# A change to a kernel

A Trainium2 kernel in raw Bass. Each change is traced through the code before it is run; then its result is given, and at the end why.

## The inputs

From the reference program:

~~~python
kernel_name = 'mk_gnn_ffn_d1_gnn_r8_3f4dca'
~~~

The reference program's inputs, by name, type and shape:

~~~text
x: float32 [6250, 256]
src: int32 [100000]
dst: int32 [100000]
L0_gnn_W: float32 [4, 256, 64]
L0_gnn_attn: float32 [4, 128]
L0_gnn_W_out: float32 [256, 256]
L0_ffn_router_w: float32 [8, 256]
L0_ffn_w1: float32 [8, 256, 256]
L0_ffn_b1: float32 [8, 256]
L0_ffn_w2: float32 [8, 256, 256]
L0_ffn_b2: float32 [8, 256]
~~~

## The kernel

This version passes the check below. Parts that the changes do not touch are left out, as marked.

~~~python
from contextlib import ExitStack
import concourse.bass as bass
from concourse import mybir
F32 = mybir.dt.float32
F32R = mybir.dt.float32r
BF16 = mybir.dt.bfloat16
I32 = mybir.dt.int32
U32 = mybir.dt.uint32
ALU = mybir.AluOpType
ACT = mybir.ActivationFunctionType
AX = mybir.AxisListType.X
ENG = mybir.EngineType
P = 128
BIG = 1.0e30
EPS = 1e-5
Q = 125
BT = 16
def gnn_ffn_kernel(nc, x, src, dst, W, attn, W_out, rw, w1, b1, w2, b2, out):
    N, D = x.shape
    E = src.shape[0]
    H, _, DH = W.shape
    NE = rw.shape[0]
    KC = D // P
    HW = DH + 1
    ROW = H * HW
    WIDE = ROW + H
    NB = N // Q
    CH = 800
    NCH = E // CH
    assert NB * Q == N and NCH * CH == E and NCH <= P and NB <= P
    TILES = (E + (P - 1) * NB) // P
    NBAT = -(-max(TILES, (E + P * NB) // P) // BT)
    NTS = NBAT * BT
    G = -(-(NTS + 1) // P)
    GT = G * P
    QUADS = BT // 4
    RING = 3
    AB = 3
    ZW = BT * H
    OHQ = 4
    GB = 3
    GROUPS = -(-NB // GB)
    size = lambda g: min(GB, NB - g * GB)
    parts = lambda g: [range(0, 2)] + ([range(2, 3)] if size(g) == 3 else [])
    START = 8
    PER = 3 * BT
    most = (E + P * NB) // P
    def tiles_of(g):
        nb = min(NB, (g + 1) * GB)
        return NTS if nb == NB else most * nb // NB
    def internal(name, shape, dt=F32):
        return nc.dram_tensor(name, shape, dt, kind="Internal").ap()
    table = internal("table", (N, ROW))
    dstP = internal("dstP", (E + 131, 1), I32)
    srcP = internal("srcP", (E + P, 1), I32)
    flag_d = internal("flag_d", (GT, P + 1))
    relb_d = internal("relb_d", (GT, P), BF16)
    mask_d = internal("mask_d", (4, GT))
    tab_d = internal("tab_d", (5, GT), I32)
    with ExitStack() as ctx:
        def sb(name, shape, dt=F32):
            return ctx.enter_context(nc.sbuf_tensor(name, shape, dt))
        ident = sb("ident", [P, P])
        wout_sb = sb("wout_sb", [P, KC, D])
        w1h, w1l = (sb(n, [P, NE, KC, D], F32R) for n in ("w1h", "w1l"))
        w2_sb = sb("w2_sb", [P, NE, KC, D])
        b1_sb = sb("b1_sb", [P, NE, KC])
        b2_sb = sb("b2_sb", [NE, D])
        rwh, rwl = (sb(n, [P, KC, NE], F32R) for n in ("rwh", "rwl"))
        eps_sb = sb("eps_sb", [P, 1])
        acc = sb("acc", [P, NB, ROW])
        srcE = sb("srcE", [P, GT], I32)
        relE = sb("relE", [P, GT], BF16)
        d3 = sb("d3", [P, NB * H * 3], BF16)
        rotI = sb("rotI", [1, GROUPS, 4], I32)
        iotaR = sb("iotaR", [P, P])
        pid = sb("pid", [P, 1])
        zc = sb("zc", [P, 1])
        kmask = sb("kmask", [ZW, 2, BT])
        sel = sb("sel", [ZW, H])
        selT = sb("selT", [H, ZW])
        with ExitStack() as st:
            def s1(name, shape, dt=F32):
                return st.enter_context(nc.sbuf_tensor(name, shape, dt))
            def sem(name):
                return st.enter_context(nc.semaphore("p_" + name))
            bank = [st.enter_context(nc.psum_tensor(f"bank{i}", [P, 512], F32)) for i in range(8)]
            xall = acc[:, :, 0:D]
            wraw = s1("wraw", [P, KC, H, DH])
            att1 = s1("att1", [1, H * 2 * DH])
            warm = s1("warm", [P, 1])
            wprod = s1("wprod", [P, KC, H, DH])
            wcat = s1("wcat", [P, KC, WIDE])
            rwr = s1("rwr", [NE, D])
            CUT = [0, 10, 22, 36, NB]
            NCK = len(CUT) - 1
            HB = 20
            RS = HB // 2
            stat = s1("stat", [P, NB, 6])
            var = s1("var", [P, NB])
            sd = s1("sd", [P, NB])
# ... lines 102 to 158 left out
            SPLIT = 112
            def load_x(eng, c):
                b0, b1_ = CUT[c], CUT[c + 1]
                eng.dma_start(xall[0:SPLIT, b0:b1_, :], xv[0:SPLIT, b0:b1_, :]).then_inc(ld_x[c], 16)
                eng.dma_start(xall[SPLIT:Q, b0:b1_, :], xv[SPLIT:Q, b0:b1_, :]).then_inc(ld_x[c], 16)
            SRCAT, RELAT, ROOT = 40, 46, [7, 19, 27]
            with nc.Block() as block:
# ... lines 166 to 229 left out
                def _(dve):
                    v = nc.vector
                    n_dv = [0]
                    def link(ins):
                        n_dv[0] += 1
                        ins.then_inc(dv, 1)
                        dve.wait_ge(dv, n_dv[0])
# ... lines 237 to 242 left out
                    v.tensor_scalar(diag1[:, :], ident[0:NCH, 0:NCH], firstF[:, 0:1], None, ALU.mult).then_inc(d1, 1)
                    idv = ident[0:ZW, 0:ZW]
                    v.tensor_reduce(kmask[:, 0, :], idv.rearrange("p (k h) -> p k h", h=H), AX, ALU.add).then_inc(sel_ok, 1)
                    v.tensor_reduce(kmask[:, 1, :], idv.rearrange("p (k h) -> p k h", h=H), AX, ALU.add).then_inc(sel_ok, 1)
# ... lines 247 to 254 left out
                    def sums(c):
                        dve.wait_ge(ld_x[c], 32)
                        for b in range(CUT[c], CUT[c + 1]):
                            v.bn_stats(stat[0:Q, b, :], xall[0:Q, b, :]).then_inc(bn_ok, 1)
                    def variance(c):
                        dve.wait_ge(bn_ok, CUT[c + 1])
                        v_, s_ = var[0:Q, CUT[c]:CUT[c + 1]], stat[0:Q, CUT[c]:CUT[c + 1], :]
                        v.tensor_tensor(s_[:, :, 2], s_[:, :, 2], s_[:, :, 5], ALU.add).then_inc(dv, 1)
                        n_dv[0] += 1
                        link(v.tensor_tensor(v_, s_[:, :, 1], s_[:, :, 4], ALU.subtract))
                        link(v.scalar_tensor_tensor(v_, v_, 0.25, v_, ALU.mult, ALU.mult))
                        v.scalar_tensor_tensor(v_, s_[:, :, 2], 1.0 / D, v_, ALU.mult, ALU.add).then_inc(sd_in, 1)
                    def norm(c):
                        dve.wait_ge(sd_out, c + 1)
                        b0, b1_ = CUT[c], CUT[c + 1]
                        v.reciprocal(rstd[0:Q, b0:b1_], sd[0:Q, b0:b1_]).then_inc(rs_ok, 1)
# ... lines 271 to 378 left out
                    def two_banks(a, o_lo, o_hi, wait, n, done):
                        dve.wait_ge(wait, n)
                        v.tensor_copy(o_lo, a[0]).then_inc(done, 1)
                        v.tensor_copy(o_hi, a[1]).then_inc(done, 1)
# ... lines 383 to 414 left out
                def _(pe):
                    T = nc.tensor
# ... lines 417 to 420 left out
                    def turn(b):
                        if b in CUT:
                            pe.wait_ge(ld_x[CUT.index(b)], 32)
                        if b >= 2:
                            pe.wait_ge(trc, b - 1)
                        for k in range(KC):
                            t = T.transpose(bank[b % 2][:, k * Q:(k + 1) * Q], xall[0:Q, b, k * P:(k + 1) * P], ident[0:Q, 0:Q])
                        t.then_inc(tr, 1)
                    def product(b):
                        pe.wait_ge(trc, b + 1)
                        if b >= 3:
                            pe.wait_ge(prc, b - 2)
                            pe.wait_ge(dN_ok, b - 2)
                        for k in range(KC):
                            m = T.matmul(bank[2 + b % 3][0:Q, 0:WIDE], xnT[:, b % 2, k, :], wcat[:, k, :], start=k == 0, stop=k == KC - 1)
                        m.then_inc(pr, 1)
                    def turns(a, n, done):
                        for g in range(G):
                            t = T.transpose(bank[6 + g // 4][0:n, g % 4 * P:(g % 4 + 1) * P], a[:, g, :], ident[:])
                        t.then_inc(done, 1)
# ... lines 441 to 473 left out
                def _(act):
                    A = nc.scalar
                    act.dma_start(att1[:, :], attn.rearrange("(o h) d -> o (h d)", o=1)).then_inc(ld_a, 16)
                    for h in range(H):
                        act.dma_start(wraw[:, :, h, :], W[h].rearrange("(k p) d -> p k d", p=P)).then_inc(ld_w, 16)
                    act.dma_start(rwr[:, :], rw).then_inc(ld_r, 16)
                    act.wait_ge(setup, 15)
                    A.activation(warm[:, :], eps_sb[:, :], ACT.Sqrt, bias=zc[:, 0:1]).then_inc(warm_ok, 1)
                    act.wait_ge(ld_w, 16 * H)
                    for k in range(KC):
                        A.copy(wcat[:, k, 0:ROW].rearrange("p (h w) -> p h w", h=H)[:, :, 0:DH], wraw[:, k]).then_inc(wc_ok, 1)
                    def root(c):
                        b0, b1_ = CUT[c], CUT[c + 1]
                        act.wait_ge(sd_in, c + 1)
                        A.activation(sd[0:Q, b0:b1_], var[0:Q, b0:b1_], ACT.Sqrt, bias=eps_sb[0:Q, 0:1]).then_inc(sd_out, 1)
                    def copy_t(b):
                        act.wait_ge(tr, b + 1)
                        if b >= 2:
                            act.wait_ge(pr, b - 1)
                        A.copy(xnT[:, b % 2].rearrange("p k n -> p (k n)"), bank[b % 2][:, 0:KC * Q]).then_inc(trc, 1)
                    def copy_h(b):
                        act.wait_ge(pr, b + 1)
                        m = b // 2
                        if m >= RS and b % 2 == 0:
                            act.wait_ge(row_st[m % RS], 32 * (m // RS))
                        if b in CUT:
                            act.wait_ge(rs_ok, CUT.index(b) + 1)
                        A.mul(hrow[0:Q, b % HB, :], bank[2 + b % 3][0:Q, 0:ROW], rstd[0:Q, b:b + 1]).then_inc(prc, 1)
                        A.mul(dN[0:Q, b, :], bank[2 + b % 3][0:Q, ROW:WIDE], rstd[0:Q, b:b + 1]).then_inc(dN_ok, 1)
                    copy_t(0)
                    for b in range(NB):
                        if b + 1 < NB:
                            copy_t(b + 1)
                        if b == 0:
                            root(0)
                        copy_h(b)
                        if b in ROOT:
                            root(ROOT.index(b) + 1)
        with ExitStack() as st:
            def s2(name, shape, dt=F32):
                return st.enter_context(nc.sbuf_tensor(name, shape, dt))
            def sem(name):
                return st.enter_context(nc.semaphore("e_" + name))
            agg_ps = st.enter_context(nc.psum_tensor("agg_ps", [P, AB, 512], F32))
            aggf = agg_ps[:, :, :].rearrange("p b c -> p (b c)")
            kbank, hb0, hb1, ob0, ob1 = (st.enter_context(nc.psum_tensor(n, [P, 512], F32))
                                                for n in ("kbank", "hb0", "hb1", "ob0", "ob1"))
            hbank = [hb0, hb1]
            eT_ps = kbank[0:ZW, 0:P]
            X_ps = kbank[0:H, P:P + 2 * BT].rearrange("p (s k) -> p s k", s=2)
            C_ps = kbank[0:ZW, P + 32:P + 64].rearrange("p (s k) -> p s k", s=2)
            rT_ps = kbank[:, 192:192 + ZW]
            D_ps = kbank[:, 0:3 * ZW]
            alpha_ps = kbank[:, 256:256 + ZW]
            iota_ps = kbank[:, 320:320 + P]
            sc_ps = kbank[:, 480:480 + H]
            rings = [s2(f"ring{r}", [P, BT, ROW]) for r in range(RING)]
            gathered = [sem(f"gathered{r}") for r in range(RING)]
            ring4 = [a[:, :, :].rearrange("p k (h w) -> p k h w", h=H) for a in rings]
            oh = s2("oh", [P, OHQ, 4, P])
            OT = s2("OT", [P, BT * P], BF16)
            flags = s2("flags", [ZW, 2, P + 1])
            masks = s2("masks", [H, 2, 4, BT + 1])
            tabs = s2("tabs", [1, 3, 5, BT], I32)
            dsum, eC, arg = (s2(n, [P, ZW]) for n in ("dsum", "eC", "arg"))
            FR = s2("FR", [ZW, 2 * P])
            Xm = s2("Xm", [ZW, 2, BT])
            EX = s2("EX", [H, 2, 2, BT + 1])
            CC = s2("CC", [H, 2, BT])
            tt_ = s2("tt_", [H, 1])
            DG = s2("DG", [H, H])
            ohF = s2("ohF", [H, P])
            CB = s2("CB", [ZW, 2])
            rho = s2("rho", [ZW, P])
            f2, r2 = FR[:, 0:P], FR[:, P:2 * P]
            scA = s2("scA", [P, H])
            sc = s2("sc", [P, H])
            y = s2("y", [P, 2, GB, D])
            xn = s2("xn", [P, GB, D])
            oT = s2("oT", [P, 2, KC, Q])
            cT = oT[0:NE, :, :, :].rearrange("p b k c -> p (b k c)")[:, 0:GB * Q]
            EVEN = GB * Q + GB * Q % 2
            xTh = s2("xTh", [P, 2, KC, EVEN], F32R)
            xTl = s2("xTl", [P, 2, KC, EVEN], F32R)
            hT = s2("hT", [P, 2, KC, GB * Q])
            den = s2("den", [P, GB, H])
            rden = s2("rden", [P, GB, H])
            stat = s2("stat4", [P, GB, 6])
            mv = s2("mv4", [P, GB, 2])
            sd = s2("sd4", [P, GB])
            rstd = s2("rstd4", [P, GB])
            lg = s2("lg", [P, GB, NE])
            top = s2("top", [P, GB, 8])
            topi = s2("topi", [P, GB, 8], U32)
            topf = s2("topf", [P, GB, 2])
            ex = s2("ex", [P, GB, NE + 2])
            dif = s2("dif", [P, GB, NE + 2])
            sm, rsm, psm, rps = (s2(n, [P, GB]) for n in ("sm", "rsm", "psm", "rps"))
            pr = s2("pr4", [P, GB, 2])
            wt = s2("wt", [P, GB, 2])
            cmb = s2("cmb", [P, 2, GB, NE])
            cmb2 = s2("cmb2", [P, GB, NE])
            S = {n: sem(n) for n in (
                "lk init am zr otc D e eT x1m X CC CBp rho rT arg sc al oh msg rs agg ev "
                "w1c w1l on tt oc pj x1 va sq xk tu uh ul rt lgc dif exr cm ct cc yb yd yi h1 gl y2 ya st tops").split()}
            W1AT = 33
            w1raw = acc[:, W1AT:, :].rearrange("p b c -> p (b c)")[:, 0:NE * KC * D].rearrange("p (e k n) -> p e k n", e=NE, k=KC)
            assert (NB - 1 - W1AT) * ROW >= NE * KC * D
            ld_w1, ld_ffn = sem("ld_w1"), sem("ld_ffn")
            fld = [sem(f"fld{r}") for r in range(RING)]
            x_ld = [sem(f"x_ld{u}") for u in range(2)]
            y_st = [sem(f"y_st{u}") for u in range(2)]
            WHY = "worked out on the chip from a block number that is at most NB - 1"
            def loads(eng, ap, top_):
                return nc.values_load_multi_w_load_instructions(ap, engines=[eng], min_val=0, max_val=top_,
                                                                skip_runtime_bounds_check_because=WHY)[1]
            FETCHED = 16 * 4
            fetched = lambda b: FETCHED * (b // RING + 1)
            HC = lambda g, e, f: 2 * NE * g + 2 * e + f + 1
            YC = lambda g, e, i: NE * GB * g + size(g) * e + i + 1
            TC = lambda g, part: 2 * g + part + 1
            NC_ = lambda g: GB * g + size(g)
            bytes_of = lambda g: 16 * (GB * (g // 2) + size(g))
            LAST = START + 3 * GROUPS
            def place(it):
                return ((it - START) // 3, (it - START) % 3 * BT) if it >= START - 3 else (None, 0)
            with nc.Block() as block:
                @block.sync
                def _(sp):
                    def fetch(b):
                        t0 = b * BT
                        r = b % RING
                        if b >= 1:
                            sp.wait_ge(S["D"], b)
                        if b >= 2:
                            sp.wait_ge(S["rho"], b - 1)
                        if b >= 3:
                            sp.wait_ge(S["agg"], BT * (b - 2))
                            sp.wait_ge(S["ev"], BT * (b - 2) - 1)
                            if b > 3:
                                sp.wait_ge(S["rs"], b - 3)
                        sp.dma_start(OT[:, :], relb_d[t0:t0 + BT, :].rearrange("t e -> (t e)").partition_broadcast(P)).then_inc(fld[r], 16)
                        sp.dma_start(flags[:, b % 2, :], flag_d[t0:t0 + BT, :].unsqueeze(1).to_broadcast([BT, H, P + 1])).then_inc(fld[r], 16)
                        sp.dma_start(masks[:, b % 2], mask_d[:, t0:t0 + BT + 1].partition_broadcast(H)).then_inc(fld[r], 16)
                        sp.dma_start(tabs[0:1, b % 3], tab_d[:, t0:t0 + BT].unsqueeze(0)).then_inc(fld[r], 16)
                    def load_x(g):
                        u = g % 2
                        if g >= 2:
                            sp.wait_ge(y_st[u], bytes_of(g - 2))
                        rows_ = loads(ENG.SP, rotI[0:1, g, :], (NB - 1) * Q)
                        for i in range(size(g)):
                            sp.dma_start(y[0:Q, u, i, :], x[bass.ds(rows_[i], Q), :]).then_inc(x_ld[u], 16)
                    def store_y(g):
                        u = g % 2
                        sp.wait_ge(S["ya"], YC(g, NE - 1, size(g) - 1))
                        rows_ = loads(ENG.SP, rotI[0:1, g, :], (NB - 1) * Q)
                        for i in range(size(g)):
                            sp.dma_start(out[bass.ds(rows_[i], Q), :], y[0:Q, u, i, :]).then_inc(y_st[u], 16)
                    fetch(0)
                    for it in range(-1, LAST):
                        if it + 2 < NBAT:
                            fetch(it + 2)
                        if it == -1:
# ... lines 637 to 654 left out
                def _(pool):
                    for b in range(NBAT):
                        for k in range(BT):
                            if b >= RING and k % 4 == 0:
                                pool.wait_ge(S["agg"], BT * (b - RING) + k + 4)
                            t = b * BT + k
                            pool.indirect_dma_start(out=rings[b % RING][:, k, :], out_offset=None, in_=table[:, :],
                                                    in_offset=bass.IndirectOffsetOnAxis(ap=srcE[:, t:t + 1], axis=0)).then_inc(gathered[b % RING], 16)
                @block.vector
                def _(dve):
                    v = nc.vector
                    n_lk = [0]
                    def link(ins):
                        n_lk[0] += 1
                        ins.then_inc(S["lk"], 1)
                        dve.wait_ge(S["lk"], n_lk[0])
                    def pair_(one, two):
                        n_lk[0] += 2
                        one.then_inc(S["lk"], 1)
                        two.then_inc(S["lk"], 1)
                        dve.wait_ge(S["lk"], n_lk[0])
                    def transposed_onehot(b):
                        dve.wait_ge(fld[b % RING], fetched(b))
                        v.tensor_scalar(OT[:, :], OT[:, :], pid[:, 0:1], None, ALU.is_equal).then_inc(S["otc"], 1)
                    def onehot(b, q):
                        free = BT * b + 4 * q - 4 * OHQ + 4
                        if free > 0:
                            dve.wait_ge(S["agg"], free)
                        t0 = b * BT + 4 * q
                        v.tensor_tensor(oh[:, (4 * b + q) % OHQ], iota_ps.unsqueeze(1).to_broadcast([P, 4, P]),
                                        relE[:, t0:t0 + 4].unsqueeze(2).to_broadcast([P, 4, P]), ALU.is_equal).then_inc(S["oh"], 1)
                    def front(b):
                        dve.wait_ge(S["D"], b + 1)
                        link(v.tensor_reduce(dsum[:, :], D_ps.rearrange("p (c s) -> p c s", s=3), AX, ALU.add))
                        dve.wait_ge(gathered[b % RING], 16 * BT * (b // RING + 1))
                        zv = dsum[:, :].rearrange("p (k h) -> p k h", h=H)
                        link(v.tensor_tensor(zv, ring4[b % RING][:, :, :, DH], zv, ALU.add))
                        v.scalar_tensor_tensor(eC[:, :], dsum[:, :], 0.2, dsum[:, :], ALU.mult, ALU.max).then_inc(S["e"], 1)
                    def inside(b):
                        kf, kr = flags[:, b % 2, 0:P], flags[:, b % 2, 1:P + 1]
                        dve.wait_ge(S["eT"], b + 1)
                        pair_(v.tensor_tensor_scan(FR[:, 0:P], kf, eT_ps, -BIG, ALU.add, ALU.max),
                              v.tensor_tensor_scan(FR[:, 2 * P - 1:P - 1:-1], kr[:, ::-1], eT_ps[:, ::-1], -BIG, ALU.add, ALU.max))
                        v.tensor_tensor(Xm[:, :, :], FR[:, P - 1:P + 1].unsqueeze(2).to_broadcast([ZW, 2, BT]), kmask[:, :, :],
                                        ALU.mult).then_inc(S["x1m"], 1)
                    def across(b):
                        m, cur = masks[:, b % 2], EX[:, b % 2]
                        a, ga, gb = m[:, 0, :], m[:, 1, :], m[:, 2, :]
                        dve.wait_ge(S["X"], b + 1)
                        pair_(v.tensor_tensor_scan(cur[:, 0, 1:BT + 1], ga[:, 0:BT], X_ps[:, 0, :], cur[:, 0, 0:1], ALU.add, ALU.max),
                              v.tensor_tensor_scan(cur[:, 1, BT - 1::-1], gb[:, BT - 1::-1], X_ps[:, 1, ::-1], -BIG, ALU.add, ALU.max))
                        link(v.scalar_tensor_tensor(tt_[:, :], cur[:, 0, 0:1], cur[:, 1, 0:1], a[:, 0:1], ALU.subtract, ALU.subtract))
                        pair_(v.tensor_tensor(CC[:, 0, :], cur[:, 0, 0:BT], a[:, 0:BT], ALU.add),
                              v.tensor_tensor(CC[:, 1, :], cur[:, 1, 1:BT + 1], a[:, 1:BT + 1], ALU.add))
                        pair_(v.tensor_copy(EX[:, (b + 1) % 2, 0, 0:1], cur[:, 0, BT:BT + 1]),
                              v.tensor_scalar(DG[:, :], ident[0:H, 0:H], tt_[:, 0:1], 0.0, ALU.mult, ALU.min))
                        v.tensor_scalar(ohF[:, :], iotaR[0:H, :], m[:, 3, 0:1], None, ALU.is_equal).then_inc(S["CC"], 1)
                    def whole(b):
                        kf, kr = flags[:, b % 2, 0:P], flags[:, b % 2, 1:P + 1]
                        dve.wait_ge(S["CBp"], b + 1)
                        pair_(v.tensor_tensor(Xm[:, :, :], C_ps, kmask[:, :, :], ALU.mult),
                              v.tensor_copy(scA[:, :], sc_ps))
                        link(v.tensor_reduce(CB[:, :], Xm[:, :, :], AX, ALU.add))
                        pair_(v.tensor_tensor_scan(f2[:, :], kf, eT_ps, CB[:, 0:1], ALU.add, ALU.max),
                              v.tensor_tensor_scan(r2[:, ::-1], kr[:, ::-1], eT_ps[:, ::-1], CB[:, 1:2], ALU.add, ALU.max))
                        v.tensor_tensor(rho[:, :], f2[:, :], r2[:, :], ALU.max).then_inc(S["rho"], 1)
                    def argument(b):
                        dve.wait_ge(S["rT"], b + 1)
                        v.tensor_tensor(arg[:, :], eC[:, :], rT_ps, ALU.subtract).then_inc(S["arg"], 1)
                    first = {}
                    def bank_of_first(b):
                        first["at"] = loads(ENG.DVE, tabs[0:1, b % 3, 0, 0:4], (AB - 1) * 512)[0]
                    def rescale(b):
                        dve.wait_ge(S["sc"], b + 1)
                        dve.wait_ge(S["agg"], BT * b)
                        dve.wait_ge(S["zr"], BT * b - 1)
                        a = aggf[:, bass.ds(first["at"], ROW)].rearrange("p (h w) -> p h w", h=H)
                        v.tensor_tensor(a, a, sc[:, :].unsqueeze(2).to_broadcast([P, H, HW]), ALU.mult).then_inc(S["rs"], 1)
                    def message(b, q):
                        if q == 0:
                            dve.wait_ge(S["al"], 2 * (b + 1))
                        m = ring4[b % RING][:, 4 * q:4 * q + 4, :, 0:DH]
                        al = alpha_ps[:, 4 * H * q:4 * H * (q + 1)].rearrange("p (k h) -> p k h", h=H).unsqueeze(3)
                        v.tensor_tensor(m, m, al.to_broadcast([P, 4, H, DH]), ALU.mult).then_inc(S["msg"], 1)
                    def edges(it, k):
                        b = it + 1
                        if k == 2 and 0 <= it < NBAT:
                            if b < NBAT:
                                dve.wait_ge(S["D"], b + 1)
                            onehot(it, 3)
                        if b >= NBAT:
                            return
                        if k in (4, 8):
                            onehot(b, {4: 0, 8: 1}[k])
                        if k == 15:
                            if b >= 1:
                                rescale(b)
                            onehot(b, 2)
                        if k == 2:
                            front(b)
                        elif k == 3:
                            inside(b)
                        elif k == 5:
                            across(b)
                        elif k == 7:
                            whole(b)
                        elif k == 9:
                            argument(b)
                        elif k == 10 and b >= 1:
                            bank_of_first(b)
                        if k == 10 and b + 1 < NBAT:
                            transposed_onehot(b + 1)
                        if 11 <= k <= 14:
                            message(b, k - 11)
                    acc4 = acc[:, :, :].rearrange("p b (h w) -> p b h w", h=H)
                    def divide(g):
                        n, j0 = size(g), g * GB
                        dve.wait_ge(S["ev"], tiles_of(g))
                        link(v.tensor_scalar(den[0:Q, 0:n, :], acc4[0:Q, j0:j0 + n, :, DH], 1e-8, None, ALU.add))
                        link(v.reciprocal(rden[0:Q, 0:n, :], den[0:Q, 0:n, :]))
                        if g > 0:
                            dve.wait_ge(S["tu"], TC(g - 1, 1))
                        v.tensor_tensor(xn[0:Q, 0:n, :].rearrange("p b (h w) -> p b h w", h=H), acc4[0:Q, j0:j0 + n, :, 0:DH],
                                        rden[0:Q, 0:n, :].unsqueeze(3).to_broadcast([Q, n, H, DH]), ALU.mult).then_inc(S["on"], 1)
                    def residual(g, part):
                        u, blocks = g % 2, parts(g)[part]
                        i0, n = blocks[0], len(blocks)
                        dve.wait_ge(x_ld[u], bytes_of(g))
                        dve.wait_ge(S["pj"], TC(g, part))
                        yb_ = y[0:Q, u, i0:i0 + n, :]
                        v.tensor_tensor(yb_, yb_, ob1[0:Q, 0:n * D].rearrange("p (b d) -> p b d", d=D), ALU.add).then_inc(S["x1"], 1)
                        dve.wait_ge(S["x1"], TC(g, part))
                        for i in blocks:
                            link(v.bn_stats(stat[0:Q, i, :], y[0:Q, u, i, :]))
                    def variance(g):
                        n = size(g)
                        m_, v_, s_ = mv[0:Q, 0:n, 0], mv[0:Q, 0:n, 1], stat[0:Q, 0:n, :]
                        pair_(v.tensor_tensor(m_, s_[:, :, 1], s_[:, :, 4], ALU.add),
                              v.tensor_tensor(v_, s_[:, :, 1], s_[:, :, 4], ALU.subtract))
                        pair_(v.tensor_scalar(m_, m_, 0.5, None, ALU.mult),
                              v.tensor_tensor(v_, v_, v_, ALU.mult))
                        pair_(v.tensor_tensor(s_[:, :, 2], s_[:, :, 2], s_[:, :, 5], ALU.add),
                              v.tensor_scalar(v_, v_, 0.25, None, ALU.mult))
                        v.scalar_tensor_tensor(v_, s_[:, :, 2], 1.0 / D, v_, ALU.mult, ALU.add).then_inc(S["va"], 1)
                    def norm(g):
                        u, n = g % 2, size(g)
                        dve.wait_ge(S["sq"], g + 1)
                        link(v.reciprocal(rstd[0:Q, 0:n], sd[0:Q, 0:n]))
                        for i in range(n):
                            v.tensor_scalar(xn[0:Q, i, :], y[0:Q, u, i, :], mv[0:Q, i, 0:1], rstd[0:Q, i:i + 1], ALU.subtract, ALU.mult).then_inc(S["xk"], 1)
                    def split_x(g, part):
                        u, blocks = g % 2, parts(g)[part]
                        c0, n = blocks[0] * Q, len(blocks)
                        dve.wait_ge(S["uh"], TC(g, part))
                        cols = lambda a: a[:, u, :, c0:c0 + n * Q].rearrange("p k (b c) -> p b k c", c=Q)
                        v.tensor_tensor(cols(xTl), ob1[:, 0:n * KC * Q].rearrange("p (b k c) -> p b k c", k=KC, c=Q), cols(xTh),
                                        ALU.subtract).then_inc(S["ul"], 1)
                    def best_two(g):
                        n = size(g)
                        dve.wait_ge(S["rt"], g + 1)
                        v.tensor_copy(lg[0:Q, 0:n, :], ob1[0:Q, 0:n * NE].rearrange("p (b e) -> p b e", e=NE)).then_inc(S["lgc"], 1)
                        dve.wait_ge(S["lgc"], g + 1)
                        for i in range(n):
                            v.max(top[0:Q, i, :], lg[0:Q, i, :]).then_inc(S["tops"], 1)
                        dve.wait_ge(S["tops"], 2 * GB * g + n)
                        for i in range(n):
                            v.max_index(topi[0:Q, i, :], top[0:Q, i, :], lg[0:Q, i, :]).then_inc(S["tops"], 1)
                        dve.wait_ge(S["tops"], 2 * GB * g + 2 * n)
                    def differences(g):
                        n = size(g)
                        first = top[0:Q, 0:n, 0:1]
                        link(v.tensor_copy(topf[0:Q, 0:n, :], topi[0:Q, 0:n, 0:2]))
                        link(v.tensor_tensor(dif[0:Q, 0:n, 0:NE], lg[0:Q, 0:n, :], first.to_broadcast([Q, n, NE]), ALU.subtract))
                        v.tensor_tensor(dif[0:Q, 0:n, NE:NE + 2], top[0:Q, 0:n, 0:2], first.to_broadcast([Q, n, 2]), ALU.subtract).then_inc(S["dif"], 1)
                    def combine(g):
                        u, n = g % 2, size(g)
                        dve.wait_ge(S["exr"], g + 1)
                        link(v.tensor_reduce(sm[0:Q, 0:n], ex[0:Q, 0:n, 0:NE], AX, ALU.add))
                        link(v.reciprocal(rsm[0:Q, 0:n], sm[0:Q, 0:n]))
                        link(v.tensor_tensor(pr[0:Q, 0:n, :], ex[0:Q, 0:n, NE:NE + 2], rsm[0:Q, 0:n].unsqueeze(2).to_broadcast([Q, n, 2]), ALU.mult))
                        link(v.tensor_reduce(psm[0:Q, 0:n], pr[0:Q, 0:n, :], AX, ALU.add))
                        link(v.tensor_scalar(psm[0:Q, 0:n], psm[0:Q, 0:n], 1e-12, None, ALU.max))
                        link(v.reciprocal(rps[0:Q, 0:n], psm[0:Q, 0:n]))
                        link(v.tensor_tensor(wt[0:Q, 0:n, :], pr[0:Q, 0:n, :], rps[0:Q, 0:n].unsqueeze(2).to_broadcast([Q, n, 2]), ALU.mult))
                        if g >= 2:
                            dve.wait_ge(S["ct"], g - 1)
                        o1, o2 = cmb[0:Q, u, 0:n, :], cmb2[0:Q, 0:n, :]
                        ids = iotaR[0:Q, 0:NE].unsqueeze(1).to_broadcast([Q, n, NE])
                        pair_(v.tensor_tensor(o1, ids, topf[0:Q, 0:n, 0:1].to_broadcast([Q, n, NE]), ALU.is_equal),
# ... lines 844 to 847 left out
                    def begin_y(g):
                        u, n = g % 2, size(g)
                        v.tensor_tensor(y[0:Q, u, 0:n, :], y[0:Q, u, 0:n, :], xn[0:Q, 0:n, :], ALU.add).then_inc(S["yi"], 1)
                    def accumulate(g, e, i):
                        u = g % 2
                        o = ob0 if i != 1 else ob1
                        dve.wait_ge(S["y2"], YC(g, e, i))
                        if e == 0:
                            dve.wait_ge(S["cm"], g + 1)
                            dve.wait_ge(S["yi"], g + 1)
                        else:
                            dve.wait_ge(S["ya"], YC(g, e - 1, i))
                            dve.wait_ge(S["yd"], TC(g, i // 2))
                        v.scalar_tensor_tensor(y[0:Q, u, i, :], o[0:Q, 0:D], cmb[0:Q, u, i, e:e + 1], y[0:Q, u, i, :],
                                               ALU.mult, ALU.add).then_inc(S["ya"], 1)
                    def bias(g, part):
                        u, blocks = g % 2, parts(g)[part]
                        i0, n = blocks[0], len(blocks)
                        dve.wait_ge(S["yb"], TC(g, part))
                        dve.wait_ge(S["ya"], YC(g, 0, size(g) - 1))
                        yb_ = y[0:Q, u, i0:i0 + n, :]
                        v.tensor_tensor(yb_, yb_, ob1[0:Q, 0:n * D].rearrange("p (b d) -> p b d", d=D), ALU.add).then_inc(S["yd"], 1)
                    def experts(g, s):
                        e, j = s // 6, s % 6
                        if j == 1:
                            accumulate(g, e, 0)
                            if e == 1 and size(g) == 3:
                                bias(g, 1)
                        elif j == 3:
                            accumulate(g, e, 1)
                        elif j == 4 and size(g) == 3:
                            accumulate(g, e, 2)
                        elif j == 5 and e == 0:
                            bias(g, 0)
# ... lines 882 to 895 left out
                            split_x(g, 1)
                        elif s == 36:
                            best_two(g)
                        elif s == 37:
                            differences(g)
                        elif s == 43:
                            combine(g)
                        elif s == 47:
                            begin_y(g)
                    v.tensor_copy(iota_ps, iotaR[:, :]).then_inc(S["init"], 1)
                    for a in (xTh, xTl):
                        v.tensor_scalar(a[:, :, :, EVEN - 1:EVEN], ident[:, 0:2 * KC].rearrange("p (u k c) -> p u k c", u=2, c=1),
                                        0.0, None, ALU.mult).then_inc(S["init"], 1)
                    v.memset(agg_ps[:, :, :], 0.0).then_inc(S["am"], 1)
                    v.memset(EX[:, :, :, :], -BIG).then_inc(S["init"], 1)
                    dve.wait_ge(S["init"], 4)
                    transposed_onehot(0)
                    def low_w1(e):
                        dve.wait_ge(S["w1c"], e + 1)
                        v.tensor_tensor(w1l[:, e, :, :], w1raw[:, e, :, :], w1h[:, e, :, :], ALU.subtract).then_inc(S["w1l"], 1)
                    def blocks(it, k):
                        if it == 1 and k < NE:
                            low_w1(k)
                        p, s0 = place(it)
                        if p is not None and 0 <= p < GROUPS:
                            experts(p, s0 + k)
                        if p is not None and p + 1 < GROUPS:
                            prepare(p + 1, s0 + k)
                    for it in range(-1, LAST):
                        for k in range(BT):
                            edges(it, k)
                            blocks(*((it, k - 1) if k > 0 else (it - 1, BT - 1)))
                    blocks(LAST - 1, BT - 1)
                @block.tensor
                def _(pe):
                    T = nc.tensor
                    def d_of_edges(b, half):
                        if half == 0:
                            pe.wait_ge(fld[b % RING], fetched(b))
                            pe.wait_ge(S["otc"], b + 1)
                            if b > 0:
                                pe.wait_ge(S["arg"], b)
                                pe.wait_ge(S["msg"], QUADS * b)
                                pe.wait_ge(S["oh"], QUADS * b - 1)
                        at = loads(ENG.PE, tabs[0:1, b % 3, 2, 8 * half:8 * half + 8], (NB - 1) * 3 * H)
                        for j in range(8):
                            t = 8 * half + j
                            m = T.matmul(D_ps[:, t * 3 * H:(t + 1) * 3 * H], OT[:, t * P:(t + 1) * P], d3[:, bass.ds(at[j], 3 * H)],
                                         start=True, stop=True)
                        if half == 1:
                            m.then_inc(S["D"], 1)
                    def chain(b, k):
                        if k == 3:
                            pe.wait_ge(S["e"], b + 1)
                            T.transpose(eT_ps, eC[:, :], ident[:]).then_inc(S["eT"], 1)
                        elif k == 5:
                            pe.wait_ge(S["x1m"], b + 1)
                            pe.wait_ge(S["oh"], QUADS * b + 1)
                            T.matmul(kbank[0:H, P:P + 2 * BT], sel[:, :], Xm[:, :, :].rearrange("p s k -> p (s k)"), start=True, stop=True).then_inc(S["X"], 1)
                        elif k == 7:
                            pe.wait_ge(S["CC"], b + 1)
                            T.matmul(kbank[0:ZW, P + 32:P + 64], selT[:, :], CC[:, :, :].rearrange("p s k -> p (s k)"), start=True, stop=True)
                            T.matmul(sc_ps, ohF[:, :], DG[:, :], start=True, stop=True).then_inc(S["CBp"], 1)
                        elif k == 9:
                            pe.wait_ge(S["rho"], b + 1)
                            pe.wait_ge(S["oh"], QUADS * b + 2)
                            T.transpose(rT_ps, rho[:, :], ident[0:ZW, 0:ZW]).then_inc(S["rT"], 1)
                    half = {}
                    def bank_of_tiles(b, h):
                        if h == 0:
                            pe.wait_ge(fld[b % RING], fetched(b))
                        half["at"] = loads(ENG.PE, tabs[0:1, b % 3, 0, 8 * h:8 * h + 8], (AB - 1) * 512)
                    def aggregate(b, k):
                        t, q = b * BT + k, k // 4
                        if k % 4 == 0:
                            pe.wait_ge(S["msg"], QUADS * b + q + 1)
                            pe.wait_ge(S["oh"], QUADS * b + q + 1)
                        if k == 0 and b > 0:
                            pe.wait_ge(S["rs"], b)
                        if t == 0:
                            pe.wait_ge(S["am"], 1)
                        elif t > 1:
                            pe.wait_ge(S["zr"], t - 1)
                        T.matmul(aggf[:, bass.ds(half["at"][k % 8], ROW)], oh[:, (4 * b + q) % OHQ, k % 4, :], rings[b % RING][:, k, :],
                                 start=False, stop=True, skip_group_check=True).then_inc(S["agg"], 1)
                    def ahead(it, k):
                        if k in (0, 1) and it + 1 < NBAT:
                            d_of_edges(it + 1, k)
                        if k % 8 == 7:
                            b, h = (it, 1) if k == 7 else (it + 1, 0)
                            if 0 <= b < NBAT:
                                bank_of_tiles(b, h)
                    def edges(it, k):
                        if it + 1 < NBAT:
                            chain(it + 1, k)
                        if 0 <= it < NBAT:
                            aggregate(it, k)
                    def exact(out_, lhs, rhs):
                        terms = [(lo, hi2) for (_, lo), (hi2, _) in zip(lhs, rhs)]
                        terms += [(hi, lo2) for (hi, _), (_, lo2) in zip(lhs, rhs)]
                        terms += [(hi, hi2) for (hi, _), (hi2, _) in zip(lhs, rhs)]
                        for j, (a, b_) in enumerate(terms):
                            t = T.matmul(out_, a, b_, start=j == 0, stop=j == len(terms) - 1)
                        return t
                    def hidden(g, e, f):
                        u, w = g % 2, size(g) * Q + size(g) * Q % 2
                        if e == 0 and f == 0:
                            pe.wait_ge(S["init"], 4)
                            pe.wait_ge(S["w1l"], NE)
                            pe.wait_ge(S["ul"], TC(g, len(parts(g)) - 1))
                        if HC(g, e, f) > 2:
                            pe.wait_ge(S["gl"], HC(g, e, f) - 2)
                        fs = slice(f * P, (f + 1) * P)
                        exact(hbank[f][:, 0:w], [(w1h[:, e, k, fs], w1l[:, e, k, fs]) for k in range(KC)],
                              [(xTh[:, u, k, 0:w], xTl[:, u, k, 0:w]) for k in range(KC)]).then_inc(S["h1"], 1)
                    def output(g, e, i):
                        last = size(g) - 1
                        if i == 0:
                            pe.wait_ge(S["gl"], HC(g, e, 1))
                            if e > 0:
                                pe.wait_ge(S["ya"], YC(g, e - 1, 2 if last == 2 else 0))
                            elif g > 0:
                                pe.wait_ge(S["ya"], YC(g - 1, NE - 1, 2))
                        elif i == 1:
                            if e == 0:
                                pe.wait_ge(S["cc"], g + 1)
                            else:
# ... lines 1023 to 1042 left out
                    def turn(src_, blocks, done):
                        for j, i in enumerate(blocks):
                            for k in range(KC):
                                t = T.transpose(ob1[:, (j * KC + k) * Q:(j * KC + k + 1) * Q], src_[0:Q, i, k * P:(k + 1) * P], ident[0:Q, 0:Q])
                        t.then_inc(S[done], 1)
                    def after_output(g, e):
                        if 0 <= g < GROUPS:
                            pe.wait_ge(S["ya"], YC(g, e, 1))
# ... lines 1051 to 1087 left out
                    def weights(g):
                        after_output(g - 1, 7)
                        pe.wait_ge(S["lgc"], g + 1)
                        pe.wait_ge(S["cm"], g + 1)
                        for i in range(size(g)):
                            t = T.transpose(ob1[0:NE, i * Q:(i + 1) * Q], cmb[0:Q, g % 2, i, :], ident[0:Q, 0:Q])
                        t.then_inc(S["ct"], 1)
                    def bias(g, part):
                        pe.wait_ge(S["cc"], g + 1)
                        pe.wait_ge(S["ya"], YC(g, 0, 1))
                        if part == 1:
                            pe.wait_ge(S["yd"], TC(g, 0))
                        for j, i in enumerate(parts(g)[part]):
                            t = T.matmul(ob1[0:Q, j * D:(j + 1) * D], cT[:, i * Q:(i + 1) * Q], b2_sb[:, :], start=True, stop=True)
                        t.then_inc(S["yb"], 1)
# ... lines 1103 to 1132 left out
                def _(act):
                    A = nc.scalar
# ... lines 1135 to 1155 left out
                    def evacuate_last():
                        act.wait_ge(S["agg"], NTS)
                        act.wait_ge(S["ev"], NTS - 1)
                        A.copy(acc[:, NB - 1, :], agg_ps[:, (NB - 1) % AB, 0:ROW]).then_inc(S["ev"], 1)
                    def weigh(b):
                        act.wait_ge(S["arg"], b + 1)
                        if b > 0:
                            act.wait_ge(S["msg"], QUADS * b)
                            act.wait_ge(S["rs"], b - 1)
                        A.activation(alpha_ps, arg[:, :], ACT.Exp).then_inc(S["al"], 1)
                        A.activation(ring4[b % RING][:, :, :, DH], arg[:, :].rearrange("p (k h) -> p k h", h=H), ACT.Exp).then_inc(S["al"], 1)
                        A.activation(sc[:, :], scA[:, :], ACT.Exp).then_inc(S["sc"], 1)
                    def gelu(g, e, f):
                        w = size(g) * Q
                        act.wait_ge(ld_ffn, 16 * 4)
                        act.wait_ge(S["h1"], HC(g, e, f))
                        if 8 * g + e >= 2:
                            g2, e2 = (g, e - 2) if e >= 2 else (g - 1, e + NE - 2)
                            act.wait_ge(S["y2"], YC(g2, e2, size(g2) - 1))
                        A.activation(hT[:, e % 2, f, 0:w], hbank[f][:, 0:w], ACT.Gelu, bias=b1_sb[:, e, f:f + 1]).then_inc(S["gl"], 1)
                    def prepare(g, s):
# ... lines 1177 to 1201 left out
                        elif s == 42:
                            act.wait_ge(S["dif"], g + 1)
                            A.activation(ex[0:Q, 0:n, :], dif[0:Q, 0:n, :], ACT.Exp).then_inc(S["exr"], 1)
                    def high_w1(e):
                        act.wait_ge(ld_w1, 16)
                        A.copy(w1h[:, e, :, :], w1raw[:, e, :, :]).then_inc(S["w1c"], 1)
                    def weights(g):
                        act.wait_ge(S["ct"], g + 1)
                        act.wait_ge(S["pj"], TC(g, len(parts(g)) - 1))
                        A.copy(cT[:, 0:size(g) * Q], ob1[0:NE, 0:size(g) * Q]).then_inc(S["cc"], 1)
                    for it in range(-1, LAST):
                        p, s0 = place(it)
                        for k in range(BT):
                            if it * BT + k == W1AT:
                                act.wait_ge(S["w1l"], NE)
                            if 0 <= it < NBAT:
                                evacuate(it, k)
                            if it == 0 and k >= BT - NE:
                                high_w1(k - BT + NE)
                            elif it == NBAT and k == 0:
                                evacuate_last()
                            if k == 10 and it + 1 < NBAT:
                                weigh(it + 1)
                            if p is None:
# ... lines 1226 to 1237 left out
_INS = ['x', 'src', 'dst', 'L0_gnn_W', 'L0_gnn_attn', 'L0_gnn_W_out', 'L0_ffn_router_w', 'L0_ffn_w1', 'L0_ffn_b1', 'L0_ffn_w2', 'L0_ffn_b2']
_OUTS = [((6250, 256), 'float32')]
def kernel(**inputs):
# ... lines 1241 to 1246 left out
    for name in _INS:
        a = _np.ascontiguousarray(inputs[name])
        arrays[f"in_{name}_dram"] = a
        args.append(nc.dram_tensor(f"in_{name}_dram", a.shape, _mybir.dt.from_np(a.dtype), kind="ExternalInput").ap())
    for i, (shape, dtype) in enumerate(_OUTS):
        dt = _mybir.dt.from_np(_np.dtype(dtype))
        args.append(nc.dram_tensor(f"out_{i}_dram", shape, dt, kind="ExternalOutput").ap())
# ... lines 1254 to 1258 left out
~~~

## The check

Each version is built for the chip and then run in the instruction-level simulator with its race detector on. The run must end, and the outputs must be finite and agree with the reference within bounds. A version can fail by a data race, a semaphore race, a deadlock, NaN or inf, wrong values, a read of memory that it has not written, or a refusal by the build. The simulator fills memory that was never written with NaN and refuses most reads of bytes that still belong to an earlier tile.

## Change 1, to the kernel above

~~~diff
--- before.py
+++ after.py
@@ -37,7 +37,7 @@
     RING = 3
     AB = 3
     ZW = BT * H
-    OHQ = 4
+    OHQ = 5
     GB = 3
     GROUPS = -(-NB // GB)
     size = lambda g: min(GB, NB - g * GB)
@@ -535,7 +535,8 @@
             flags = s2("flags", [ZW, 2, P + 1])
             masks = s2("masks", [H, 2, 4, BT + 1])
             tabs = s2("tabs", [1, 3, 5, BT], I32)
-            dsum, eC, arg = (s2(n, [P, ZW]) for n in ("dsum", "eC", "arg"))
+            dsum, eC = (s2(n, [P, ZW]) for n in ("dsum", "eC"))
+            arg = dsum
             FR = s2("FR", [ZW, 2 * P])
             Xm = s2("Xm", [ZW, 2, BT])
             EX = s2("EX", [H, 2, 2, BT + 1])
@@ -544,8 +545,8 @@
             DG = s2("DG", [H, H])
             ohF = s2("ohF", [H, P])
             CB = s2("CB", [ZW, 2])
-            rho = s2("rho", [ZW, P])
             f2, r2 = FR[:, 0:P], FR[:, P:2 * P]
+            rho = f2
             scA = s2("scA", [P, H])
             sc = s2("sc", [P, H])
             y = s2("y", [P, 2, GB, D])
@@ -566,13 +567,13 @@
             top = s2("top", [P, GB, 8])
             topi = s2("topi", [P, GB, 8], U32)
             topf = s2("topf", [P, GB, 2])
-            ex = s2("ex", [P, GB, NE + 2])
             dif = s2("dif", [P, GB, NE + 2])
+            ex = dif
             sm, rsm, psm, rps = (s2(n, [P, GB]) for n in ("sm", "rsm", "psm", "rps"))
             pr = s2("pr4", [P, GB, 2])
             wt = s2("wt", [P, GB, 2])
             cmb = s2("cmb", [P, 2, GB, NE])
-            cmb2 = s2("cmb2", [P, GB, NE])
+            cmb2 = dif[:, :, 0:NE]
             S = {n: sem(n) for n in (
                 "lk init am zr otc D e eT x1m X CC CBp rho rT arg sc al oh msg rs agg ev "
                 "w1c w1l on tt oc pj x1 va sq xk tu uh ul rt lgc dif exr cm ct cc yb yd yi h1 gl y2 ya st tops").split()}
@@ -744,12 +745,14 @@
                             onehot(it, 3)
                         if b >= NBAT:
                             return
-                        if k in (4, 8):
-                            onehot(b, {4: 0, 8: 1}[k])
-                        if k == 15:
-                            if b >= 1:
-                                rescale(b)
+                        if k in (4, 6):
+                            onehot(b, {4: 0, 6: 1}[k])
+                        if k == 8:
                             onehot(b, 2)
+                            if b + 1 < NBAT:
+                                transposed_onehot(b + 1)
+                        if k == 15 and b >= 1:
+                            rescale(b)
                         if k == 2:
                             front(b)
                         elif k == 3:
@@ -762,8 +765,6 @@
                             argument(b)
                         elif k == 10 and b >= 1:
                             bank_of_first(b)
-                        if k == 10 and b + 1 < NBAT:
-                            transposed_onehot(b + 1)
                         if 11 <= k <= 14:
                             message(b, k - 11)
                     acc4 = acc[:, :, :].rearrange("p b (h w) -> p b h w", h=H)
@@ -954,11 +955,12 @@
                             T.matmul(kbank[0:H, P:P + 2 * BT], sel[:, :], Xm[:, :, :].rearrange("p s k -> p (s k)"), start=True, stop=True).then_inc(S["X"], 1)
                         elif k == 7:
                             pe.wait_ge(S["CC"], b + 1)
+                            pe.wait_ge(S["oh"], QUADS * b + 2)
                             T.matmul(kbank[0:ZW, P + 32:P + 64], selT[:, :], CC[:, :, :].rearrange("p s k -> p (s k)"), start=True, stop=True)
                             T.matmul(sc_ps, ohF[:, :], DG[:, :], start=True, stop=True).then_inc(S["CBp"], 1)
                         elif k == 9:
                             pe.wait_ge(S["rho"], b + 1)
-                            pe.wait_ge(S["oh"], QUADS * b + 2)
+                            pe.wait_ge(S["oh"], QUADS * b + 3)
                             T.transpose(rT_ps, rho[:, :], ident[0:ZW, 0:ZW]).then_inc(S["rT"], 1)
                     half = {}
                     def bank_of_tiles(b, h):
~~~

### Trace

1. The diff, hunk by hunk.
 - `OHQ = 5`: ring `oh` goes from 4 to 5 slots; the writer's wait and both slot indices use it.
 - `arg = dsum`: one [P, ZW] buffer in two roles (DVE, ACT).
 - `rho = f2`: the forward half of `FR` also holds the maximum.
 - `ex = dif`, `cmb2 = dif[:, :, 0:NE]`: three router buffers become one.
 - `edges`: `onehot(b, 1)` goes from k=8 to k=6, `onehot(b, 2)` from k=15 to k=8, and `transposed_onehot(b + 1)` from k=10 to k=8. These touch `kbank` (iota), `oh`, `OT`, `oh` and `otc`.
 - `chain`: k=7 gains `wait_ge(S["oh"], QUADS * b + 2)`; k=9 now asks for +3.

2. Sizes. The code implies H=4, DH=64, D=256, NE=8: ROW=260, ZW=64, NB=50. E is at most 102400, which gives GT=896 near that size.

3. Space, since `oh` grows by 2048 bytes while 256+512+120+96=984 leave: net +1064. Outer scope per partition: ident 512, wout 2048, w1h/w1l 32768, w2 16384, b1/b2/rw/eps 1220, acc 52000, srcE 3584, relE 1792, d3 1200, rotI 272, iotaR 512, pid/zc 8, masks and selectors 400: 112700. Inner scope: rings 49920, oh 10240, OT 4096, flags/masks/tabs 2536, dsum/eC 512, FR 1024, Xm/EX/CC 528, small chain items 572, y 6144, xn 3072, oT 2000, xTh/xTl 12032, hT 6000, router and statistics buffers 936: 99612. The sum is 212312. The Trainium skill's SBUF page puts usable space at about 208 KiB, which is 212992. Rounding every tensor up to 32 bytes would add about 504, giving 212816. It fits narrowly.

4. Does the ring index still protect `oh`? Let n = 4b+q. Slot n%5 was last filled by n-5, whose four matmuls finish at agg = 4(n-5)+4 = 4n-16. The code waits for `BT * b + 4 * q - 4 * OHQ + 4` = 16b+4q-16, the same number. First trips: n=0..4 need none; n=5 (b=1, q=1) takes slot 0 and waits for agg 4. Middle: b=10, q=2, n=42, slot 2, waits 152; n=37 covers tiles 148..151. PE reads `(4 * b + q) % OHQ`. Exact.

5. Can the earlier onehots wait on PE work that waits on them? At DVE (it, 8), with b=it+1, `onehot(b, 2)` wants agg 16b-8, meaning aggregate(it, 7). PE issues that after chain(b, 7), which needs CC (DVE k=5) and oh 4b+2 (DVE k=6), both earlier on DVE. `onehot(b, 1)` at k=6 wants 16b-12, meaning aggregate(it, 3), behind only chain(b, 3) among batch b's chain steps. The old code at k=8 waited for 16b+4-12 = 16b-8 as well, so that point on DVE demands no more of PE and its interleaved blocks than before. Chain(b, 9) waits for oh 4b+3, issued at DVE k=8 ahead of `argument(b)`. No cycle shows.

6. Does the moved `transposed_onehot(b + 1)` wait on something later? It needs fetch(b+1), which asks for D ≥ b+1 (taken by front(b) at k=2), rho ≥ b, agg ≥ 16(b-1), `ev` ≥ 16(b-1)-1 and rs ≥ b-2, none produced by DVE after (it, 8). SP issues that fetch first in iteration it. Part of SP's other order is left out and is not guessed at. Overwriting `OT` is safe: D ≥ b+1 means PE finished reading batch b's copy before the DMA began.

7. All chain regions and iota share one bank, `kbank`, and the skill's PSUM page makes two engines in one bank and quadrant an error even at different columns. Could a moved onehot overlap a PE write?
 - `onehot(b, 0)` at k=4 follows `inside`, which waited for eT; the next PE write, chain 5, waits for oh 4b+1.
 - `onehot(b, 1)` at k=6 follows `across`, which waited for X. The next PE write, chain 7, signalled by CC alone, could have overlapped it; the added `wait_ge(S["oh"], QUADS * b + 2)` shuts that.
 - `onehot(b, 2)` at k=8 follows `whole`, which waited for CBp; chain 9 now waits for +3.
 - `onehot(it, 3)` still follows D ≥ b+1, and d_of_edges(b+1) waits for oh 4b+3, msg and arg.
 For b=0 the counts are 1, 2, 3, and (0,3) makes 4; issue order is still 0,1,2,3 per batch, so every count names the intended instruction.

8. ACT writes `alpha_ps` in the same bank. `weigh(b)` waits for arg b+1; `argument` waited for rT, and chain 9 waited for oh 4b+3. So `onehot(b, 2)` has completed. After it DVE touches the bank again only in `message`, which waits for al.

9. `arg = dsum`. Is dsum still wanted when `argument(b)` writes it? Its last read makes eC and signals `e`; chain 3 waits for that, and `argument` waits for rT much later. Is arg still being read when front(b+1) reduces into it? Both ACT reads signal al, and `message(b, 0)` on DVE waits for `2 * (b + 1)` before front(b+1). Ordered both ways.

10. `rho = f2`. The maximum writes exactly the elements it reads as in0, after `pair_` has waited for both scans. chain(b, 9) reads it; inside(b+1) rewrites FR only after `argument(b)` saw rT. The carry read `FR[:, P - 1:P + 1]` belongs to `inside`, before `whole` rewrites. `rho[:, :]` on a slice is the form already used for `f2[:, :]`.

11. `ex = dif`. The Exp runs elementwise in place after `S["dif"]`, covering all 10 columns written by `differences`. `combine` waits for exr. `differences(g+1)` comes later on DVE, so ACT's read is finished.

12. `cmb2 = dif[:, :, 0:NE]`. Is ex dead when cmb2 is filled? Both uses, `sm` and `pr`, are linked and waited well before `pair_`. The tail of `combine` is left out; the printed weights are already in `wt`. The next write, differences(g+1), is at s=37, after `accumulate(g, 0, ...)` waited for cm g+1 at s=1. No reader is left exposed in the printed lines.

13. At the end, it=NBAT-1 gives b=NBAT: only `onehot(it, 3)` runs and then the return; `b + 1 < NBAT` guards the transposed copy, and rescale still waits for agg 16b at k=15.

14. Weighing: no race, cycle or stale read follows from the printed lines. The riskiest new access is the iota read of `onehot(b, 1)` beside chain 7's matmul, closed by the added oh wait. The residual doubt is the thin SBUF margin and the unseen parts. The forecast is a pass.

Verdict before the run: it passes the check (chance of passing: 86 in 100).

### Result

The version passed the check. It also gave the right result on a Trainium2 chip.

## Why change 1 passed

A near version failed with a data race:

~~~text
PsumBankConflict: PSUM bank conflict (core 0): Activation WRITE(kbank) and the earlier DVE READ(kbank) both use PSUM bank 3, partitions 0-31, and nothing orders them: the earlier instruction is DVE instruction #228 and engine Activation is only synchronized with DVE instructions through #227.
Prior Instruction I-5431 : DVE TensorTensor out=[dt.float32@oh_set+1024:[[2560, 128], [1, 512]]] in=[dt.float32@kbank_set+320:[[512, 128], [0, 4], [1, 128]], dt.bfloat16@relE_set+8:[[896, 128], [1, 4], [0, 128]]] op=AluOpType.is_equal  update:S[e_oh]++1
[cut]
~~~

From that version to this one:

~~~diff
--- before.py
+++ after.py
@@ -748,8 +748,8 @@
                         if k in (4, 6):
                             onehot(b, {4: 0, 6: 1}[k])
-                        if k == 8 and b + 1 < NBAT:
-                            transposed_onehot(b + 1)
-                        if k == 10:
+                        if k == 8:
                             onehot(b, 2)
+                            if b + 1 < NBAT:
+                                transposed_onehot(b + 1)
                         if k == 15 and b >= 1:
                             rescale(b)
@@ -961,4 +961,5 @@
                         elif k == 9:
                             pe.wait_ge(S["rho"], b + 1)
+                            pe.wait_ge(S["oh"], QUADS * b + 3)
                             T.transpose(rT_ps, rho[:, :], ident[0:ZW, 0:ZW]).then_inc(S["rT"], 1)
                     half = {}
~~~

The easiest place to break was the moved `onehot(b, 2)`. It reads `iota_ps`, which lies in `kbank` with `alpha_ps`, and `weigh(b)` on ACT writes `alpha_ps` after only `act.wait_ge(S["arg"], b + 1)` as its tie to this batch's DVE work.

The near version ran `onehot(b, 2)` at k=10, behind `argument(b)` at k=9. ACT's wait on `arg` therefore stopped one DVE instruction short. The message says so: the DVE read is #228 and ACT is synchronized through #227, which is likely `argument`. Its operand `relE_set+8` is b=0, q=2, and the blamed ACT write is likely the `alpha_ps` Exp.

This version runs it at k=8, before `argument`, so `arg` covers it. `pe.wait_ge(S["oh"], QUADS * b + 3)` at chain k=9 also holds `rT` back until that one-hot is done, and keeps PE's transpose into `kbank` off the same read. In the kernel before the change `onehot(b, 2)` sat at k=15, after `message` had waited for `al`.

The rule is the message's bank check; the Trainium skill's PSUM page agrees that two engines in one bank and quadrant conflict even at different columns. On a chip the near version is not run.

The trace in hindsight. The forecast was right. Step 8 decided it: arg, rT and oh 4b+3 order `onehot(b, 2)` before ACT's write; step 7 covers PE's writes.

Step 8 is false in "DVE touches the bank again only in `message`": `argument` at k=9 also reads `rT_ps` there, and `weigh`'s arg wait covers it.

Step 3 is false in "would add about 504, giving 212816": rounding each listed tensor up to 32 bytes adds 520, giving 212832, still within about 208 KiB. Its unrounded sum 212312 and net +1064 recount correctly.

Steps 6 and 12 lean partly on left-out lines (SP's other order, the tail of `combine`). The pass settles the build's space and finds no cycle or race in those parts; the message's strides 2560 and 896 confirm the five-slot `oh` and GT.

To carry over. When an instruction that reads a shared PSUM bank is moved along its engine's queue, check for every other engine that reads or writes that bank after it whether its wait names this instruction or a later one, and not the one just before it.
